# A change to a kernel

A Trainium2 kernel in raw Bass. Each change is traced through the code before it is run; then its result is given, and at the end why.

## The inputs

The reference program's inputs, by name, type and shape:

~~~text
L0_attn_hidden_states: float32 [1, 4096, 256]
L0_attn_Wq: float32 [256, 256]
L0_attn_bq: float32 [256]
L0_attn_Wk: float32 [256, 256]
L0_attn_bk: float32 [256]
L0_attn_Wv: float32 [256, 256]
L0_attn_bv: float32 [256]
L0_attn_Wo: float32 [256, 256]
L0_attn_bo: float32 [256]
L0_attn_rel_W: float32 [3, 512]
L0_attn_rel_b: float32 [3]
L0_attn_logical_bias: float32 [16, 3]
L0_attn_gate_W: float32 [16, 256]
L0_attn_gate_b: float32 [16]
L0_ffn_Wg: float32 [256, 8]
L0_ffn_W1: float32 [8, 256, 1024]
L0_ffn_b1: float32 [8, 1024]
L0_ffn_W2: float32 [8, 1024, 256]
L0_ffn_b2: float32 [8, 256]
~~~

## The kernel

This version passes the check below. Parts that the changes do not touch are left out, as marked.

~~~python
from contextlib import ExitStack
import concourse.bass as bass
from concourse import mybir
F32 = mybir.dt.float32
F16 = mybir.dt.float16
U32 = mybir.dt.uint32
I32 = mybir.dt.int32
ALU = mybir.AluOpType
ACT = mybir.ActivationFunctionType
AX = mybir.AxisListType
P = 128
S, D, H, HD = 4096, 256, 16, 16
NT = S // P
# ... lines 14 to 16 left out
NB, BI = 8, 8
IS = P // 2
PARTS = 4
JU = 512
UNITS = S // JU
# ... lines 22 to 25 left out
E, F, TOP = 8, 1024, 2
FT = F // P
TB = 512
# ... lines 29 to 38 stand in the diff
PAIRN = PAIRS * MXU
MX_RING = 3
AHEAD = 16
# ... lines 42 to 66 left out
def identity_into(nc, pool, t, zeroed, made):
    nc.gpsimd.memset(t, 0.0).then_inc(zeroed, 1)
    pool.wait_ge(zeroed, 1)
    nc.gpsimd.affine_select(out=t, in_=t, compare_op=ALU.not_equal, fill=1.0, base=0,
                            pattern=[[-1, P]], channel_multiplier=1).then_inc(made, 1)
def project_inputs(nc, kst, vp, hidden, wqT, bq, wkT, bk, wvT, bv, relT, rel_b, lbT, gwT, gate_b,
                   q_dram, c_dram, const_dram, dj_dram):
    with ExitStack() as ctx:
        def sb(name, shape, dt=F32):
            return ctx.enter_context(nc.sbuf_tensor("a_" + name, shape, dt))
        def sem(name):
            return ctx.enter_context(nc.semaphore("a_" + name))
        ps = ctx.enter_context(nc.psum_tensor("a_ps", [P, 8, 512], F32))
# ... lines 80 to 107 left out
        x_in = [sem(f"x_in{q}") for q in range(4)]
        w_in, zeroed, ident_made, ones_made = (sem(n) for n in ("w_in", "zeroed", "ident_made", "ones_made"))
        dve_step, q_scaled = sem("dve_step"), sem("q_scaled")
        var_done, std_done, xn_done, wts_done = (sem(n) for n in ("var_done", "std_done", "xn_done", "wts_done"))
        pe_job, act_job, dve_job, hi_done = sem("pe_job"), sem("act_job"), sem("dve_job"), sem("hi_done")
        dj_out = [sem("dj_out0"), sem("dj_out1")]
        ez_done, consts_done, c_done = sem("ez_done"), sem("consts_done"), sem("c_done")
        stored = sem("stored")
        k_filled = {2: sem("k_filled2"), 3: sem("k_filled3")}
# ... lines 117 to 135 left out
        def _(sp):
            for q in range(4):
                sp.dma_start(x[:, 8 * q:8 * q + 8, :],
                             hidden.rearrange("o (t p) d -> (o p) t d", p=P)[:, 8 * q:8 * q + 8, :]).then_inc(x_in[q], 16)
# ... lines 140 to 274 left out
        def _(act):
# ... lines 276 to 293 left out
            def job(n):
# ... lines 295 to 307 left out
                if kind == "T":
                    nc.scalar.copy(xnT[:, j % 2, (j // 2) * 512:(j // 2) * 512 + 512], ps[:, n % 8, :]).then_inc(act_job, 1)
                if kind == "DJ":
                    if j >= 2:
                        act.wait_ge(dj_out[j % 2], 16 * (j // 2))
                    nc.scalar.copy(dj32[:, j % 2, :], ps[0:4, n % 8, :]).then_inc(act_job, 1)
# ... lines 314 to 328 left out
            for n in range(done, len(kinds)):
                if kinds[n] == ("DJ", 0):
                    act.wait_ge(dve_job, dve_before(n))
                    nc.scalar.activation(gate[:, :, :], g[:, :, 0:H], ACT.Exp, scale=-1.0).then_inc(ez_done, 1)
                job(n)
        @block.tensor
        def _(pe):
            pe.wait_ge(ident_made, 1)
            for n, (kind, j) in enumerate(kinds):
# ... lines 338 to 340 left out
                if kind == "T":
                    c, tb = j % 2, j // 2
                    pe.wait_ge(xn_done, 4 * tb + 4)
# ... lines 344 to 376 left out
def attend(nc, kst, vp, dj_dram, q_dram, c_dram, const_dram, m_dram, att_dram, xs_dram):
    with ExitStack() as ctx:
        def sb(name, shape, dt=F32):
            return ctx.enter_context(nc.sbuf_tensor("b_" + name, shape, dt))
        def sem(name):
            return ctx.enter_context(nc.semaphore("b_" + name))
# ... lines 383 to 397 left out
        rhi = sb("rhi", [P, 4, JU], F16)
        rlo = sb("rlo", [P, 4, JU], F16)
        mxp = sb("mxp", [P, H, MXU])
        mrow = sb("mrow", [P, H])
        m16 = sb("m16", [P, H], F16)
# ... lines 403 to 409 stand in the diff
                 "d_ready", "e_ready", "sum_ready", "ln_ready", "r_ready", "hi_ready", "lo_ready",
                 "r_in0", "r_in1",
                 "acc_read", "o_turned", "att_step", "att_made", "att_out", "sp_waited", "pool_waited", "zeros_made", "zero_out")
        s = {n: sem(n) for n in names}
# ... lines 414 to 421 left out
        def sp_dj(sp, u):
            sp.dma_start(dj[:, u].rearrange("p n j -> p (n j)"),
                         dj_dram[u].rearrange("(k n) j -> k (n j)", k=2).unsqueeze(1).broadcast_to([2, IS, 2 * JU])).then_inc(s[f"dj_in{min(u // 2, 1)}"], 16)
        def sp_consts(sp, x, par):
# ... lines 426 to 434 left out
            sp.dma_start(bound[:, par],
                         const_dram[bass.ds(x, 1)].rearrange("o p n -> (o p) n")[:, 4:4 + H]).then_inc(s[f"const_in{par}"], 16)
# ... lines 437 to 453 left out
        def sp_m_in(sp, x, par):
            sp.wait_ge(s["m_out"], 16 * x + 16)
            waited(sp)
            for side in range(2):
# ... lines 458 to 466 stand in the diff
            sp.wait_ge(s["cval_zeroed"], 1)
            for x in range(2):
                sp_consts(sp, x, x)
            for u in range(2):
                sp_dj(sp, u)
            sp_q(sp, 1, 1, 1)
# ... lines 473 to 479 stand in the diff
                sp_r(sp, 0, 0, side, range(3))
            sp_m_out(sp, 0)
            sp_m_in(sp, 0, 0)
            def chunk(c, par, nth, last, slot4):
                more = not last and not (isinstance(c, int) and c + 2 >= NT)
                for u in range(UNITS):
                    for step, (side, parts) in enumerate(((0, (0, 1)), (0, (2,)), (1, (0,)), (1, (1, 2)))):
# ... lines 487 to 489 left out
                        if u + 1 < UNITS:
# ... lines 491 to 494 left out
                            sp_m_out(sp, c + 1)
                        if u == M_UNIT and step == 2 and not last:
# ... lines 497 to 504 stand in the diff
                        sp_consts(sp, c + 2, par)
# ... lines 506 to 512 stand in the diff
                pool.wait_ge(s["m_in"], 32 * (x + 1))
                if not (isinstance(x, int) and x < 2):
                    pool.wait_ge(s["scores_ready"], STEPS * (x - 1))
            nc.gpsimd.tensor_tensor(cm[:, par, half],
                                    cval[:, par, :, half:H:2].unsqueeze(3).broadcast_to([P, NB, PAIRS, BI]),
                                    eye[:, :].unsqueeze(1).unsqueeze(1).broadcast_to([P, NB, PAIRS, BI]),
                                    ALU.mult).then_inc(s["c_made"], 1)
        def pool_sum(pool, x, g):
            n = 16 * x + g
            pool.wait_ge(s["e_ready"], n + 1)
            nc.gpsimd.tensor_tensor(ex[:, g % 2, 0], ex[:, g % 2, 0], ex[:, g % 2, 1], ALU.add).then_inc(s["sum_ready"], 1)
        def pool_parts(pool, x, g):
            u, n = g // 2, 16 * x + g
            pool.wait_ge(s["r_ready"], n + 1)
            if not (isinstance(x, int) and x == 0 and u < 2):
                pool.wait_ge(s[f"r_in{u % 2}"], 96 * (UNITS // 2 * x + u // 2))
# ... lines 529 to 532 left out
            nc.gpsimd.tensor_tensor(rlo[:, slot], ex[:, g % 2, 0], rhi[:, slot], ALU.subtract).then_inc(s["lo_ready"], 1)
        @block.gpsimd
        def _(pool):
# ... lines 536 to 542 stand in the diff
                pool.wait_ge(s["eye_made"], n + 1)
                nc.gpsimd.affine_select(out=eye[:, :], in_=eye[:, :], compare_op=ALU.not_equal, fill=1.0,
                                        base=-row, pattern=[[-PARTS, BI]], channel_multiplier=1).then_inc(s["eye_made"], 1)
# ... lines 546 to 565 left out
        def act_r_exp(act, x, n):
# ... lines 567 to 570 left out
            nc.scalar.activation(ex[:, k].rearrange("p n j -> p (n j)"), dl[:, k].rearrange("p n j -> p (n j)"),
                                 ACT.Exp).then_inc(s["e_ready"], 1)
        def act_r_inv(act, x, n):
# ... lines 574 to 577 left out
            nc.scalar.activation(ex[:, k, 0], ex[:, k, 0], ACT.Exp, scale=-1.0).then_inc(s["r_ready"], 1)
        @block.scalar
        def _(act):
# ... lines 581 to 584 left out
            def chunk(c, par, nth, last, slot4):
                for jt in range(NT):
                    for half in range(2):
                        act.wait_ge(s["scores_ready"], STEPS * c + 2 * jt + half + 1)
                        nc.scalar.activation(pr[:, jt % 2, half, :], sc[:, half].rearrange("p a b -> p (a b)"),
                                             ACT.Exp).then_inc(s["p_ready"], 1)
# ... lines 591 to 596 left out
        def dve_d(dve, x, par, nth, g, n):
            u, side = g // 2, g % 2
            if g == 0 and n == 0:
                dve.wait_ge(s[f"const_in{par}"], 80 * nth)
# ... lines 601 to 610 left out
        def dve_m(dve, x, par, nth):
            dve.wait_ge(s["mx_used"], 2 * PAIRN * (x + 1))
            nc.vector.tensor_reduce(mrow[:, :], mxp[:, :, :], AX.X, ALU.max).then_inc(s["m_step"], 1)
# ... lines 614 to 616 left out
            nc.vector.scalar_tensor_tensor(out=m16[:, :], in0=mrow[:, :], scalar=-1.0, in1=bound[:, par],
                                           op0=ALU.mult, op1=ALU.subtract).then_inc(s["m_neg"], 1)
# ... lines 619 to 622 left out
        def dve_out(dve, c):
            dve.wait_ge(s["o_turned"], c + 1)
            t = mx[:, OUT_BANK, :].rearrange("p (g w) -> p g w", w=32)
            nc.vector.reciprocal(rl[:, :], t[:, :, HD]).then_inc(s["att_step"], 1)
            dve.wait_ge(s["att_step"], c + 1)
            dve.wait_ge(s["att_out"], 16 * c + 16)
            nc.vector.tensor_tensor(att[:, :, :], t[:, :, 0:HD], rl[:, :].unsqueeze(2).broadcast_to([P, H, HD]),
                                    ALU.mult).then_inc(s["att_made"], 1)
# ... lines 631 to 670 left out
        def pe_relation(pe, c, par, jt, half):
# ... lines 672 to 674 left out
            if jt % 4 == 0 and half == 0:
                pe.wait_ge(s[f"r_in{u % 2}"], 96 * (UNITS // 2 * c + u // 2 + 1))
# ... lines 677 to 701 left out
        def pe_pair(pe, x, par, nth, slot4, n, bank):
            pair, j0 = n // MXU, n % MXU * 512
            if n == 0:
                pe.wait_ge(s[f"q_in{par}"], 32 * nth)
# ... lines 706 to 737 left out
        def _(pe):
# ... lines 739 to 746 left out
            def chunk(c, par, nth, last, slot4):
                more = not last and not (isinstance(c, int) and c + 2 >= NT)
                for jt in range(NT):
# ... lines 750 to 753 left out
                    pe_step_pair(pe, c, par, nth, slot4, jt, 0, last, more)
                    pe_pv(pe, c, jt)
                    pe_step_pair(pe, c, par, nth, slot4, jt, 1, last, more)
                    if jt == OUT_AT:
# ... lines 758 to 764 stand in the diff
        def sem(name):
# ... lines 766 to 777 stand in the diff
        ident = sb("ident", [P, P])
        earlier = sb("earlier", [P, P])
# ... lines 780 to 784 left out
        lg = sb("lg", [P, NT, E])
        top = sb("top", [P, NT, 8])
        topi = sb("topi", [P, NT, 8], U32)
# ... lines 788 to 796 stand in the diff
        here = sb("here", [P, E])
        base = sb("base", [P, E])
        steps8 = sb("steps8", [P, 8])
        cmp = sb("cmp", [P, E, 8])
        below = sb("below", [P, E, E])
        nblk = sb("nblk", [P, E])
        first_blk = sb("first_blk", [P, E])
        slot = sb("slot", [P, NT, E])
        slot_r = sb("slot_r", [P, TOP, NT, E])
        pos_f = sb("pos_f", [P, TOP, NT])
        pos = sb("pos", [P, TOP, NT], U32)
        blk_cmp = sb("blk_cmp", [1, NBLK, E])
        blk_f = sb("blk_f", [1, NBLK])
        blk_s = sb("blk_s", [1, NBLK, E])
# ... lines 811 to 834 stand in the diff
            s[f"h_in{q}"] = sem(f"h_in{q}")
# ... lines 836 to 843 stand in the diff
            return sp.value_load(blk_r[0:1, b:b + 1], min_val=0, max_val=ROOMS - 1)
# ... lines 845 to 850 stand in the diff
        def fetch_first(sp, b):
            par = b % 2
            e = sp.value_load(blk_e[0:1, b:b + 1], min_val=0, max_val=E - 1)
            if b >= 1:
                sp.wait_ge(s["w1_lo"], b)
            if b >= 4:
                sp.wait_ge(s["relu_done"], FT * (b - 3))
            sp.dma_start(w1r[:, :].rearrange("p (c f) -> p c f", c=KC),
                         w1[bass.ds(e, 1)].rearrange("o (c p) f -> p (o c) f", p=P)).then_inc(s[f"w1_in{par}"], 16)
            sp.dma_start(b1b[:, b % 4], b1[bass.ds(e, 1)].rearrange("o (p f) -> (o p) f", f=FT)).then_inc(s[f"w1_in{par}"], 16)
        def fetch_second(sp, b):
            par = b % 2
            e = sp.value_load(blk_e[0:1, b:b + 1], min_val=0, max_val=E - 1)
            if b >= 1:
                sp.wait_ge(s["w2_lo"], b)
            if b >= 4:
# ... lines 867 to 876 stand in the diff
                             (wgs[:, :, :], wg.rearrange("(c p) n -> p c n", p=P)),
                             (bob[:, :], bo.partition_broadcast(P))):
                sp.dma_start(dst, src).then_inc(s["w_in"], 16)
            for q in range(4):
# ... lines 881 to 914 stand in the diff
            pool.wait_ge(s["ones_made"], 2)
            nc.gpsimd.affine_select(out=earlier[:, :], in_=ones[:, :], compare_op=ALU.is_gt, fill=0.0, base=0,
                                    pattern=[[1, P]], channel_multiplier=-1).then_inc(s["tri_made"], 1)
            pool.wait_ge(s["w_in"], 16 * N_W)
            for t in range(0, NT, 4):
                if t % 8 == 0:
                    pool.wait_ge(s[f"h_in{t // 8}"], 16)
                nc.gpsimd.tensor_tensor(x1[:, t:t + 4, :], x1[:, t:t + 4, :],
                                        bob[:, :].unsqueeze(1).broadcast_to([P, 4, D]), ALU.add).then_inc(s["bias_added"], 1)
            for t in range(NT):
# ... lines 925 to 950 stand in the diff
                t = GT * g + 2 * j
                dve.wait_ge(s["projected"], 2 * g + j + 1)
                nc.vector.tensor_tensor(x1[:, t:t + 2, :], x1[:, t:t + 2, :], ps[:, 2 + j, :].rearrange("p (t d) -> p t d", t=2),
                                        ALU.add).then_inc(s["x1_added"], 1)
        def variances(dve, g, links):
            tiles = range(GT * g, GT * g + GT)
            for j in range(2):
                dve.wait_ge(s["x1_added"], 2 * g + j + 1)
                for t in tiles[2 * j:2 * j + 2]:
                    links(nc.vector.bn_stats(stats[:, t], x1[:, t]), t == tiles[-1])
            for t in tiles:
                links(nc.vector.bn_aggr(mv[:, t], stats[:, t]), t == tiles[-1])
            nc.vector.tensor_scalar(rstd[:, GT * g:GT * g + GT], mv[:, GT * g:GT * g + GT, 1], EPS, None,
                                    ALU.add).then_inc(s["var_done"], 1)
        def normalise(dve, g, links):
            dve.wait_ge(s["std_done"], g + 1)
            links(nc.vector.reciprocal(rstd[:, GT * g:GT * g + GT], std[:, GT * g:GT * g + GT]), True)
            for t in range(GT * g, GT * g + GT):
# ... lines 969 to 975 stand in the diff
            nc.vector.tensor_tensor(below[:, :, :], iota_f[:, 0:E].unsqueeze(2).broadcast_to([P, E, E]),
                                    iota_f[:, 0:E].unsqueeze(1).broadcast_to([P, E, E]), ALU.is_gt).then_inc(s["base_made"], 1)
            dve.wait_ge(s["base_made"], 3)
        def choose(dve, g, links):
            tiles = slice(GT * g, GT * g + GT)
            dve.wait_ge(s["gated"], g + 1)
            nc.vector.tensor_copy(lg[:, tiles, :], ps[:, 6, 0:GT * E].rearrange("p (t e) -> p t e", e=E)).then_inc(s["lg_read"], 1)
            dve.wait_ge(s["lg_read"], g + 1)
            for t in range(GT * g, GT * g + GT):
                nc.vector.max(out=top[:, t], in_=lg[:, t]).then_inc(s["top_done"], 1)
# ... lines 986 to 992 stand in the diff
            for r in range(TOP):
                links(nc.vector.tensor_tensor(chosen[:, r, tiles], experts_b, topf[:, tiles, r:r + 1].broadcast_to([P, GT, E]),
                                              ALU.is_equal), r == TOP - 1)
            links(nc.vector.tensor_tensor(mask[:, tiles, :], chosen[:, 0, tiles], chosen[:, 1, tiles], ALU.add), True)
            if g == 0:
                dve.wait_ge(s["ones_made"], 2)
            nc.vector.tensor_reduce(here[:, :], mask[:, tiles, :].rearrange("p t e -> p e t"), AX.X, ALU.add).then_inc(s["mask_made"], 1)
            dve.wait_ge(s["mask_made"], 2 * g + 1)
            nc.vector.tensor_tensor(seen[:, g + 1], seen[:, g], here[:, :], ALU.add).then_inc(s["mask_made"], 1)
            dve.wait_ge(s["mask_made"], 2 * g + 2)
        def place(dve, g, links):
            tiles = slice(GT * g, GT * g + GT)
            dve.wait_ge(s["ranked"], g + 1)
            nc.vector.tensor_tensor(slot[:, tiles, :], ps[:, 7, 0:GT * E].rearrange("p (t e) -> p t e", e=E),
                                    base[:, :].unsqueeze(1).broadcast_to([P, GT, E]), ALU.add).then_inc(s["rank_read"], 1)
            dve.wait_ge(s["rank_read"], g + 1)
# ... lines 1009 to 1012 left out
            nc.vector.tensor_copy(pos[:, :, tiles], pos_f[:, :, tiles]).then_inc(s["pos_made"], 1)
        def blocks(dve, links):
            dve.wait_ge(s["totals_done"], 1)
# ... lines 1016 to 1024 left out
            links(nc.vector.tensor_reduce(blk_f[:, :], blk_cmp[:, :, :], AX.X, ALU.add), False)
            links(nc.vector.tensor_tensor(blk_s[:, :, :], blk_cmp[:, :, :], first, ALU.mult), True)
            links(nc.vector.tensor_reduce(blk_i[:, :], blk_s[:, :, :], AX.X, ALU.max), False)
            links(nc.vector.tensor_scalar(blk_f[:, :], blk_f[:, :], -1.0, None, ALU.add), True)
            nc.vector.tensor_copy(blk_e[:, :], blk_f[:, :]).then_inc(s["blk_made"], 1)
            links(nc.vector.tensor_tensor(blk_i[:, :], iota_f[0:1, :], blk_i[:, :], ALU.subtract), True)
# ... lines 1031 to 1053 stand in the diff
                                        ALU.subtract).then_inc(s["x_lo"], 1)
        def split_h(dve, b, f):
            n = b * FT + f
            dve.wait_ge(s["relu_done"], n + 1)
            nc.vector.tensor_copy(hT[:, b % 2, 0, f], h32[:, n % 2]).then_inc(s["h_split"], 1)
            dve.wait_ge(s["h_split"], 2 * n + 1)
            nc.vector.tensor_tensor(hT[:, b % 2, 1, f], h32[:, n % 2], hT[:, b % 2, 0, f],
                                    ALU.subtract).then_inc(s["h_split"], 1)
        def add_bias(dve, b, t):
            par, nth = b % 2, b // 2
# ... lines 1064 to 1073 stand in the diff
            def links(ins, wait):
                chain[0] += 1
                ins.then_inc(s["dve_step"], 1)
                if wait:
                    dve.wait_ge(s["dve_step"], chain[0])
            constants(dve, links)
            for step in range(GROUPS + 2):
                if step < GROUPS:
                    add_projection(dve, step)
                    variances(dve, step, links)
                if 1 <= step <= GROUPS:
                    choose(dve, step - 1, links)
                if step < GROUPS:
                    normalise(dve, step, links)
# ... lines 1088 to 1095 stand in the diff
                for i in range(BT):
                    if b < NBLK:
                        if b >= 2 and i == 0:
                            dve.wait_ge(s["down_done"], BT * (b - 1))
                        for f in range(i * FT // BT, (i + 1) * FT // BT):
                            split_h(dve, b, f)
                    if b + 1 < NBLK and i == 2:
# ... lines 1103 to 1119 stand in the diff
            for c in range(KC):
                act.wait_ge(s["x_turned"], KC * b + c + 1)
                nc.scalar.copy(xT[:, b % 2, 0, c], ps[:, 6 + c, :]).then_inc(s["x_hi"], 1)
        @block.scalar
        def _(act):
            for step in range(GROUPS + 1):
                if step < GROUPS:
                    for c in range(KC):
                        act.wait_ge(s["a_turned"], 2 * step + c + 1)
                        nc.scalar.copy(aT[:, c, step * TB:step * TB + TB], ps[:, c, :]).then_inc(s["aT_act"], 1)
                if step >= 1:
                    g = step - 1
# ... lines 1132 to 1145 stand in the diff
                    act.wait_ge(s["up_done"], n + 1)
                    if n >= 2:
                        act.wait_ge(s["h_split"], 2 * (n - 1))
                    nc.scalar.activation(h32[:, n % 2], ps[:, n % 4, :], ACT.Relu, bias=b1b[:, b % 4, f:f + 1]).then_inc(
                        s["relu_done"], 1)
                    if f == 1 and b + 1 < NBLK:
                        if b >= 1:
                            act.wait_ge(s["up_done"], FT * b)
                        split_hi(act, b + 1, w1r, w1p, "w1_in", "w1_hi")
                    if f == 3:
# ... lines 1156 to 1163 stand in the diff
            if g:
                pe.wait_ge(s["aT_act"], KC * g)
            for c in range(KC):
                for t in range(GT):
                    ins = pe.transpose(ps[:, c, t * P:t * P + P], a[:, GT * g + t, c * P:c * P + P], ident[:, :])
                ins.then_inc(s["a_turned"], 1)
        def project(pe, g):
            pe.wait_ge(s["aT_act"], KC * g + KC)
            if g:
                pe.wait_ge(s["x1_added"], 2 * g)
# ... lines 1174 to 1180 left out
        def turn_normalised(pe, g):
            pe.wait_ge(s["xn_done"], GT * g + GT)
            if g:
                pe.wait_ge(s["xnT_done"], KC * g)
# ... lines 1185 to 1188 left out
        def gate(pe, g):
            pe.wait_ge(s["xnT_done"], KC * g + KC)
            if g:
                pe.wait_ge(s["lg_read"], g)
# ... lines 1193 to 1197 left out
            ins.then_inc(s["gated"], 1)
        def rank(pe, g):
            pe.wait_ge(s["mask_made"], 2 * g + 2)
            if g:
                pe.wait_ge(s["rank_read"], g)
            tiles = slice(GT * g, GT * g + GT)
# ... lines 1204 to 1212 left out
            ins.then_inc(s["ranked"], 1)
        def turn_x(pe, b):
            pe.wait_ge(s[f"x_in{b % 2}"], 16 * (b // 2) + 16)
            if b >= 1:
                pe.wait_ge(s["x_lo"], KC * b)
            for c in range(KC):
                for t in range(BT):
                    ins = pe.transpose(ps[:, 6 + c, t * P:t * P + P], xb[:, b % 2, t, c * P:c * P + P], ident[:, :])
                ins.then_inc(s["x_turned"], 1)
        parts = ((0, 0), (1, 0), (0, 1))
        def up(pe, b, f):
# ... lines 1224 to 1226 left out
            for c in range(KC):
                for wp, xp in parts:
                    ins = pe.matmul(ps[:, n % 4, :], w1p[:, b % 2, wp, c, f:F:FT], xT[:, b % 2, xp, c],
                                    start=(c == 0 and wp == 0 and xp == 0), stop=(c == KC - 1 and xp == 1))
            ins.then_inc(s["up_done"], 1)
# ... lines 1232 to 1238 stand in the diff
                                    w2p[:, b % 2, wp, f, :], start=(f == 0 and hp == 0 and wp == 0),
                                    stop=(f == FT - 1 and wp == 1))
            ins.then_inc(s["down_done"], 1)
        @block.tensor
        def _(pe):
# ... lines 1244 to 1257 left out
            pe.matmul(ps[:, 0, 0:E], ones[:, :], seen[:, GROUPS, :], start=True, stop=True).then_inc(s["totals_done"], 1)
            pe.wait_ge(s["lg_read"], GROUPS)
            pe.wait_ge(s["rank_read"], GROUPS)
            turn_x(pe, 0)
            pe.wait_ge(s["blk_made"], 2)
            for b in range(NBLK + 1):
                for i in range(BT):
                    if b < NBLK:
                        if i == 0:
                            pe.wait_ge(s["w1_lo"], b + 1)
                            pe.wait_ge(s["x_lo"], KC * (b + 1))
# ... lines 1269 to 1272 left out
                    if b > 0:
                        if i == 0:
                            pe.wait_ge(s["w2_lo"], b)
                            pe.wait_ge(s["h_split"], 2 * FT * b)
                        down(pe, b - 1, i)
def preln_attention_moe_kernel(nc, hidden, wqT, bq, wkT, bk, wvT, bv, woT, bo, relT, rel_b, lbT, gwT, gate_b,
                               wg, w1, b1, w2, b2, out):
    with ExitStack() as ctx:
        def dram(name, shape, dt=F32):
            return nc.dram_tensor(name, shape, dt, kind="Internal").ap()
        q_dram = dram("q_parts", (NT, 2, 2, HD, PAIRS, P), F16)
        c_dram = dram("c_values", (2, 2 * NB, 2, BI, NT, H), F16)
        dj_dram = dram("key_logits", (UNITS, 4, JU))
# ... lines 1286 to 1300 stand in the diff
        ("L0_attn_gate_W", True), ("L0_attn_gate_b", False), ("L0_ffn_Wg", False), ("L0_ffn_W1", False),
        ("L0_ffn_b1", False), ("L0_ffn_W2", False), ("L0_ffn_b2", False)]
def kernel(**inputs):
# ... lines 1304 to 1318 left out
~~~

## The check

Each version is built for the chip and then run in the instruction-level simulator with its race detector on. The run must end, and the outputs must be finite and agree with the reference within bounds. A version can fail by a data race, a semaphore race, a deadlock, NaN or inf, wrong values, a read of memory that it has not written, or a refusal by the build. The simulator fills memory that was never written with NaN and refuses most reads of bytes that still belong to an earlier tile. The race detector takes semaphore waits and drains, with what follows from them, as order. Queue order serves between TensorE's matmuls and transposes, except in the row-tile case below; on another engine it does not order a compute instruction's write after an earlier compute instruction's read, whatever the distance. It also counts as data races, when nothing orders them, two engines on one PSUM bank and 32-partition quadrant, reads included; two matmuls from different row tiles of one tiling mode into one bank and quadrant; and two Pool instructions in which different Q7 cores both read or both write the same 16 partitions, the cores being counted from each operand's start partition. A wait on an engine's compute instruction covers its earlier compute instructions. Most reads of SBUF or PSUM bytes last written under another tensor's name are refused, padding included.

## Change 1, to the kernel above

~~~diff
--- before.py
+++ after.py
@@ -29,10 +29,15 @@
 BT = TB // P
 NBLK = (TOP * S - E) // TB + E
 EB = S // TB
-ZR = 9
+DX = D + 2
+ZR = 2
+NOBODY = 1.0e6
+LOGIT_MAX = 87.0
 ROOMS = E * EB + EB
+ZP = ROOMS * TB // (NT * 8 * ZR)
 GT = 4
 GROUPS = NT // GT
+BR = 3
 EPS = 1e-5
 EXP_MAX = 43.0
 MXU = S // 512
@@ -403,7 +408,7 @@
         oT = sb("oT", [P, 4, P])
         rl = sb("rl", [P, H])
         att = sb("att", [P, H, HD])
-        zeros = sb("zeros", [P, D])
+        blank = sb("blank", [P, DX])
         names = ("zeroed", "ident_made", "eye_made", "cval_zeroed", "ones_made", "att_zeroed",
                  "q_in0", "q_in1", "m_out", "m_in", "dj_in0", "dj_in1", "const_in0", "const_in1", "cval_in0", "cval_in1", "c_made",
                  "scores_ready", "relation_done", "p_ready", "pv_done", "mx_ready", "mx_used", "m_step", "m_neg",
@@ -458,9 +463,9 @@
                 row = IS * side + PARTS - 1
                 sp.dma_start(cval[row:IS * side + IS // 2:PARTS, par],
                              m_dram.rearrange("(s b i) h -> s i b h", s=2, b=NB)[side]).then_inc(s["m_in"], 16)
-        def sp_zero(sp, c):
-            sp.dma_start(xs_dram.rearrange("(n p t) d -> n p t d", n=NT, p=P)[bass.ds(c, 1)].rearrange("o p t d -> (o p) t d"),
-                         zeros[:, :].unsqueeze(1).broadcast_to([P, ZR, D])).then_inc(s["zero_out"], 16)
+        def sp_blank(sp, c, u):
+            sp.dma_start(xs_dram.rearrange("(n u p t) d -> n u p t d", n=NT, u=UNITS, t=ZR)[bass.ds(c, 1), u].rearrange("o p t d -> (o p) t d"),
+                         blank[0:ZP].unsqueeze(1).broadcast_to([ZP, ZR, DX])).then_inc(s["zero_out"], 16)
         @block.sync
         def _(sp):
             sp_q(sp, 0, 0, 0)
@@ -473,7 +478,7 @@
             for u in range(2, UNITS):
                 sp_dj(sp, u)
             sp.wait_ge(s["att_zeroed"], 1)
-            sp.wait_ge(s["zeros_made"], 1)
+            sp.wait_ge(s["zeros_made"], 2)
             sp.dma_start(att_dram[0], att[:, :, :].rearrange("p h w -> p (h w)")).then_inc(s["att_out"], 16)
             sp.wait_ge(s["ones_made"], 1)
             for side in range(2):
@@ -497,8 +502,7 @@
                             sp_m_in(sp, c + 1, 1 - par)
                     if u == 1:
                         sp_att(sp, c)
-                    if u == 4:
-                        sp_zero(sp, c)
+                    sp_blank(sp, c, u)
                     if u == 2 and more:
                         sp_q(sp, c + 2, par, (slot4 + 2) % QR)
                     if u + 1 == UNITS and more:
@@ -506,7 +510,7 @@
             in_chunks(sp, chunk)
             sp_att(sp, NT)
             sp.wait_ge(s["att_out"], 16 * NT + 32)
-            sp.wait_ge(s["zero_out"], 16 * NT)
+            sp.wait_ge(s["zero_out"], 16 * NT * UNITS)
         def pool_c(pool, x, par, nth, half):
             if half == 0:
                 pool.wait_ge(s[f"cval_in{par}"], 96 * nth)
@@ -536,7 +540,9 @@
             identity_into(nc, pool, ident[:, :], s["zeroed"], s["ident_made"])
             nc.gpsimd.memset(cval[:, :, :, :], 0.0).then_inc(s["cval_zeroed"], 1)
             nc.gpsimd.memset(att[:, :, :], 0.0).then_inc(s["att_zeroed"], 1)
-            nc.gpsimd.memset(zeros[:, :], 0.0).then_inc(s["zeros_made"], 1)
+            nc.gpsimd.memset(blank[:, :], 0.0).then_inc(s["zeros_made"], 1)
+            pool.wait_ge(s["zeros_made"], 1)
+            nc.gpsimd.memset(blank[:, D:D + 1], NOBODY).then_inc(s["zeros_made"], 1)
             nc.gpsimd.memset(eye[:, :], 0.0).then_inc(s["eye_made"], 1)
             first_rows = [32 * m + part for m in range(4) for part in range(PARTS) if part < PARTS - 1 or m % 2 == 0]
             for n, row in enumerate(first_rows):
@@ -758,7 +764,7 @@
                         pe_out(pe, c, 2 * PAIRN * NT if last else 2 * PAIRN * c + START + 4 * jt + 2)
             in_chunks(pe, chunk)
             pe_out(pe, NT, 2 * PAIRN * NT)
-def experts(nc, hidden, woT, bo, wg, w1, b1, w2, b2, att_dram, xs_dram, ys_dram, out):
+def experts(nc, hidden, woT, bo, wg, w1, b1, w2, b2, att_dram, xs_dram, sum_dram, out):
     with ExitStack() as ctx:
         def sb(name, shape, dt=F32):
             return ctx.enter_context(nc.sbuf_tensor("c_" + name, shape, dt))
@@ -766,12 +772,13 @@
             return ctx.enter_context(nc.semaphore("c_" + name))
         ps = ctx.enter_context(nc.psum_tensor("c_ps", [P, 8, 512], F32))
         x1 = sb("x1", [P, NT, D])
-        a_room = sb("a", [P, NT * D])
-        a = a_room[:, :].rearrange("p (t d) -> p t d", t=NT)
-        hT = a_room[:, :].bitcast(F16).rearrange("p (o v f t) -> p o v f t", o=2, v=2, f=FT)
+        a_room = sb("a", [P, NT * DX])
+        a_rows = a_room[:, :].rearrange("p (t d) -> p t d", t=NT)
+        a = a_rows[:, :, 0:D]
+        b_rows = sb("b", [P, BR * GT, DX])
+        hT = a_room[:, 0:NT * D].bitcast(F16).rearrange("p (o v f t) -> p o v f t", o=2, v=2, f=FT)
         aT_room = sb("aT", [P, KC * S])
         aT = aT_room[:, :].rearrange("p (c s) -> p c s", c=KC)
-        picked = (aT_room[:, :].rearrange("p (t d) -> p t d", t=NT), a)
         wo = sb("wo", [P, KC, D])
         wgs = sb("wgs", [P, KC, E])
         bob = sb("bob", [P, D])
@@ -788,9 +795,12 @@
         topf = sb("topf", [P, NT, TOP])
         iota_i = sb("iota_i", [P, NBLK], I32)
         iota_f = sb("iota_f", [P, NBLK])
-        diff = sb("diff", [P, NT])
-        e_diff = sb("e_diff", [P, NT])
-        pw = sb("pw", [P, TOP, NT])
+        token_i = sb("token_i", [P, NT], I32)
+        spare_i = sb("spare_i", [P, BT], I32)
+        spare = sb("spare", [P, BT])
+        row_token = sb("row_token", [P, 4, BT], U32)
+        row_logit = sb("row_logit", [P, 4, BT])
+        row_w = sb("row_w", [P, 4, BT])
         chosen = sb("chosen", [P, TOP, NT, E])
         mask = sb("mask", [P, NT, E])
         seen = sb("seen", [P, GROUPS + 1, E])
@@ -811,24 +821,22 @@
         blk_i = sb("blk_i", [1, NBLK])
         blk_e = sb("blk_e", [1, NBLK], I32)
         blk_r = sb("blk_r", [1, NBLK], I32)
-        shift = sb("shift", [P, E])
-        back = sb("back", [P, TOP, NT], U32)
         w1r = sb("w1r", [P, KC * F])
         w2r = sb("w2r", [P, FT * D])
         w1p = sb("w1p", [P, 2, 2, KC, F], F16)
         w2p = sb("w2p", [P, 2, 2, FT, D], F16)
         b1b = sb("b1b", [P, 4, FT])
         b2b = sb("b2b", [P, 4, D])
-        xb = sb("xb", [P, 2, BT, D])
+        xb = sb("xb", [P, 2, BT, DX])
         xT = sb("xT", [P, 2, 2, KC, TB], F16)
         h32 = sb("h32", [P, 2, TB])
         y = sb("y", [P, 2, BT, D])
         names = ("w_in", "ident_made", "iota_made", "consts", "ones_made", "tri_made", "dve_step", "bias_added", "base_made",
                  "a_turned", "aT_act", "projected", "x1_added", "var_done", "std_done", "xn_done", "xn_turned",
-                 "xnT_done", "gated", "lg_read", "top_done", "diff_made", "exp_done", "mask_made", "ranked", "rank_read",
-                 "pos_made", "back_made", "totals_done", "blk_made", "xs_out", "x_turned", "x_hi", "x_lo",
+                 "xnT_done", "gated", "lg_read", "top_done", "diff_made", "tokens_made", "rows_twice", "mask_made", "ranked", "rank_read",
+                 "pos_made", "totals_done", "blk_made", "xs_out", "x_turned", "x_hi", "x_lo",
                  "w1_hi", "w1_lo", "w2_hi", "w2_lo", "up_done", "relu_done", "h_split", "down_done", "y_done",
-                 "added", "stored")
+                 "row_kept", "row_exp", "row_sum", "w_made", "y_sum", "sums_in", "stored")
         s = {n: sem(n) for n in names}
         for q in range(4):
             s[f"a_in{q}"] = sem(f"a_in{q}")
@@ -836,8 +844,6 @@
         for par in range(2):
             for n in ("w1_in", "w2_in", "x_in", "y_out"):
                 s[f"{n}{par}"] = sem(f"{n}{par}")
-        for g in range(GROUPS):
-            s[f"picked_in{g}"] = sem(f"picked_in{g}")
         N_W = 3
         block = ctx.enter_context(nc.Block())
         def room(sp, b):
@@ -845,6 +851,7 @@
         def fetch_x(sp, b):
             if b >= 2:
                 sp.wait_ge(s["x_turned"], KC * (b - 1))
+                sp.wait_ge(s["row_kept"], 2 * (b - 1))
             sp.dma_start(xb[:, b % 2].rearrange("p t d -> p (t d)"),
                          xs_dram.rearrange("(n p t) d -> n p (t d)", p=P, t=BT)[bass.ds(room(sp, b), 1)].rearrange("o p x -> (o p) x")
                          ).then_inc(s[f"x_in{b % 2}"], 16)
@@ -867,10 +874,6 @@
                 sp.wait_ge(s["y_done"], BT * (b - 3))
             sp.dma_start(w2r[:, :], w2[bass.ds(e, 1)].rearrange("o (p f) d -> (o p) (f d)", f=FT)).then_inc(s[f"w2_in{par}"], 16)
             sp.dma_start(b2b[:, b % 4], b2[bass.ds(e, 1)].broadcast_to([P, D])).then_inc(s[f"w2_in{par}"], 16)
-        def store(sp, b):
-            sp.wait_ge(s["y_done"], BT * (b + 1))
-            sp.dma_start(ys_dram[b * TB:b * TB + TB].rearrange("(p t) d -> p (t d)", t=BT),
-                         y[:, b % 2].rearrange("p t d -> p (t d)")).then_inc(s[f"y_out{b % 2}"], 16)
         @block.sync
         def _(sp):
             for dst, src in ((wo[:, :, :], woT.rearrange("(c p) n -> p c n", p=P)),
@@ -881,34 +884,48 @@
                 t = slice(8 * q, 8 * q + 8)
                 sp.dma_start(a[:, t, :], att_dram.rearrange("t p d -> p t d")[:, t, :]).then_inc(s[f"a_in{q}"], 16)
                 sp.dma_start(x1[:, t, :], hidden.rearrange("o (t p) d -> (o p) t d", p=P)[:, t, :]).then_inc(s[f"h_in{q}"], 16)
+            for q in range(4):
+                t = slice(8 * q, 8 * q + 8)
+                sp.wait_ge(s["x1_added"], 4 * q + 4)
+                sp.dma_start(sum_dram[0:S].rearrange("(t p) d -> p t d", p=P)[:, t, :], x1[:, t, :]).then_inc(s["sums_in"], 16)
+            sp.dma_start(sum_dram[S:S + TB].rearrange("(p t) d -> p t d", t=BT), x1[:, 0:BT, :]).then_inc(s["sums_in"], 16)
             sp.wait_ge(s["blk_made"], 2)
             fetch_first(sp, 0)
             fetch_second(sp, 0)
             sp.wait_ge(s["xs_out"], 16 * TOP * NT)
-            for b in range(NBLK + 3):
+            for b in range(NBLK + 1):
                 if b < NBLK:
                     fetch_x(sp, b)
                 if 1 <= b < NBLK:
                     fetch_first(sp, b)
-                if 2 <= b <= NBLK:
+                if b >= 2:
                     fetch_second(sp, b - 1)
-                if b >= 3:
-                    store(sp, b - 3)
-            for g in range(GROUPS):
-                t = slice(g * GT, g * GT + GT)
-                sp.wait_ge(s["added"], TOP * GT * (g + 1))
-                sp.dma_start(out.rearrange("o (t p) d -> (o p) t d", p=P)[:, t, :], x1[:, t, :]).then_inc(s["stored"], 16)
-            sp.wait_ge(s["stored"], 16 * GROUPS)
+            for par in range(2):
+                sp.wait_ge(s[f"y_out{par}"], 16 * BT * ((NBLK + 1 - par) // 2))
+            sp.dma_start(out.rearrange("o (p t) d -> (o p) (t d)", p=P),
+                         sum_dram[0:S].rearrange("(p t) d -> p (t d)", p=P)).then_inc(s["stored"], 16)
+            sp.wait_ge(s["stored"], 16)
         def split_lo(eng, unit, b, raw, parts, hi, lo):
             eng.wait_ge(s[hi], b + 1)
             unit.tensor_tensor(parts[:, b % 2, 1].rearrange("p a b -> p (a b)"), raw[:, :],
                                     parts[:, b % 2, 0].rearrange("p a b -> p (a b)"), ALU.subtract).then_inc(s[lo], 1)
+        def add_rows(pool, b):
+            if b >= 1:
+                pool.wait_ge(s[f"y_out{(b - 1) % 2}"], 16 * BT * ((b - 1) // 2 + 1))
+            pool.wait_ge(s["row_kept"], 2 * (b + 1))
+            for t in range(BT):
+                pool.wait_ge(s["y_done"], BT * b + t + 1)
+                nc.gpsimd.indirect_dma_start(
+                    out=sum_dram, out_offset=bass.IndirectOffsetOnAxis(ap=row_token[:, b % 4, t:t + 1], axis=0),
+                    in_=y[:, b % 2, t, :], in_offset=None, compute_op=ALU.add).then_inc(s[f"y_out{b % 2}"], 16)
         @block.gpsimd
         def _(pool):
             nc.gpsimd.memset(ident[:, :], 0.0).then_inc(s["consts"], 1)
             nc.gpsimd.memset(ones[:, :], 1.0).then_inc(s["ones_made"], 1)
             nc.gpsimd.memset(seen[:, 0, :], 0.0).then_inc(s["ones_made"], 1)
             nc.gpsimd.iota(iota_i[:, :], pattern=[[1, NBLK]], base=0, channel_multiplier=0).then_inc(s["iota_made"], 1)
+            nc.gpsimd.iota(token_i[:, :], pattern=[[P, NT]], base=0, channel_multiplier=1).then_inc(s["iota_made"], 1)
+            nc.gpsimd.iota(spare_i[:, :], pattern=[[1, BT]], base=S, channel_multiplier=BT).then_inc(s["iota_made"], 1)
             pool.wait_ge(s["consts"], 1)
             nc.gpsimd.affine_select(out=ident[:, :], in_=ident[:, :], compare_op=ALU.not_equal, fill=1.0, base=0,
                                     pattern=[[-1, P]], channel_multiplier=1).then_inc(s["ident_made"], 1)
@@ -925,26 +942,23 @@
                 if t % GT == 0:
                     pool.wait_ge(s["xn_done"], t + GT)
                     pool.wait_ge(s["pos_made"], t // GT + 1)
+                    pool.wait_ge(s["diff_made"], 2 * (t // GT + 1))
+                    pool.wait_ge(s["rows_twice"], t // GT + 1)
                 for r in range(TOP):
                     nc.gpsimd.indirect_dma_start(
                         out=xs_dram, out_offset=bass.IndirectOffsetOnAxis(ap=pos[:, r, t:t + 1], axis=0),
-                        in_=a[:, t, :], in_offset=None).then_inc(s["xs_out"], 16)
+                        in_=b_rows[:, t % (BR * GT), :] if r else a_rows[:, t, :], in_offset=None).then_inc(s["xs_out"], 16)
+            pool.wait_ge(s["sums_in"], 16 * 5)
             for b in range(NBLK):
                 if b + 1 < NBLK:
                     if b == 0:
                         pool.wait_ge(s["w1_lo"], 1)
                     split_lo(pool, nc.gpsimd, b + 1, w1r, w1p, "w1_hi", "w1_lo")
                 split_lo(pool, nc.gpsimd, b, w2r, w2p, "w2_hi", "w2_lo")
-            pool.wait_ge(s["back_made"], 1)
-            pool.wait_ge(s["down_done"], BT * NBLK)
-            pool.wait_ge(s["y_out0"], 16 * ((NBLK + 1) // 2))
-            pool.wait_ge(s["y_out1"], 16 * (NBLK // 2))
-            for t in range(NT):
-                for r in range(TOP):
-                    nc.gpsimd.indirect_dma_start(
-                        out=picked[r][:, t, :], out_offset=None, in_=ys_dram,
-                        in_offset=bass.IndirectOffsetOnAxis(ap=back[:, r, t:t + 1], axis=0)).then_inc(
-                            s[f"picked_in{t // GT}"], 16)
+                if b >= 2:
+                    add_rows(pool, b - 2)
+            for b in (NBLK - 2, NBLK - 1):
+                add_rows(pool, b)
         def add_projection(dve, g):
             dve.wait_ge(s["bias_added"], g + 1)
             for j in range(2):
@@ -969,7 +983,9 @@
                 nc.vector.tensor_scalar(a[:, t], x1[:, t], mv[:, t, 0:1], rstd[:, t:t + 1], ALU.subtract,
                                         ALU.mult).then_inc(s["xn_done"], 1)
         def constants(dve, links):
-            dve.wait_ge(s["iota_made"], 1)
+            dve.wait_ge(s["iota_made"], 3)
+            nc.vector.tensor_copy(a_rows[:, :, D], token_i[:, :]).then_inc(s["tokens_made"], 1)
+            links(nc.vector.tensor_copy(spare[:, :], spare_i[:, :]), False)
             links(nc.vector.tensor_copy(iota_f[:, :], iota_i[:, :]), True)
             nc.vector.tensor_scalar(base[:, :], iota_f[:, 0:E], float(S), None, ALU.mult).then_inc(s["base_made"], 1)
             nc.vector.tensor_scalar(steps8[:, :], iota_f[:, 0:8], float(TB), None, ALU.mult).then_inc(s["base_made"], 1)
@@ -986,7 +1002,11 @@
             dve.wait_ge(s["top_done"], 2 * GT * g + GT)
             for t in range(GT * g, GT * g + GT):
                 nc.vector.max_index(topi[:, t], top[:, t], lg[:, t]).then_inc(s["top_done"], 1)
-            nc.vector.tensor_tensor(diff[:, tiles], top[:, tiles, 1], top[:, tiles, 0], ALU.subtract).then_inc(s["diff_made"], 1)
+            nc.vector.tensor_tensor(a_rows[:, tiles, D + 1], top[:, tiles, 1], top[:, tiles, 0], ALU.subtract).then_inc(s["diff_made"], 1)
+            if g >= BR:
+                dve.wait_ge(s["xs_out"], 16 * TOP * GT * (g - BR + 1))
+            twice = slice(GT * (g % BR), GT * (g % BR) + GT)
+            nc.vector.tensor_tensor(b_rows[:, twice, D + 1], top[:, tiles, 0], top[:, tiles, 1], ALU.subtract).then_inc(s["diff_made"], 1)
             dve.wait_ge(s["top_done"], 2 * GT * g + 2 * GT)
             links(nc.vector.tensor_copy(topf[:, tiles, :], topi[:, tiles, 0:TOP]), True)
             experts_b = iota_f[:, 0:E].unsqueeze(1).broadcast_to([P, GT, E])
@@ -1031,23 +1051,17 @@
             links(nc.vector.scalar_tensor_tensor(out=blk_i[:, :], in0=blk_f[:, :], scalar=float(EB), in1=blk_i[:, :],
                                                  op0=ALU.mult, op1=ALU.add), True)
             nc.vector.tensor_copy(blk_r[:, :], blk_i[:, :]).then_inc(s["blk_made"], 1)
-        def shares(dve, links):
-            dve.wait_ge(s["exp_done"], 1)
-            links(nc.vector.tensor_scalar(diff[:, :], e_diff[:, :], 1.0, None, ALU.add), True)
-            links(nc.vector.reciprocal(pw[:, 0], diff[:, :]), True)
-            links(nc.vector.tensor_tensor(pw[:, 1], e_diff[:, :], pw[:, 0], ALU.mult), True)
-        def places_back(dve, links):
-            links(nc.vector.scalar_tensor_tensor(out=shift[:, :], in0=first_blk[:, :], scalar=float(TB), in1=base[:, :],
-                                                 op0=ALU.mult, op1=ALU.subtract), True)
-            for r in range(TOP):
-                links(nc.vector.tensor_tensor(slot_r[:, r], chosen[:, r], shift[:, :].unsqueeze(1).broadcast_to([P, NT, E]),
-                                              ALU.mult), r == TOP - 1)
-            for r in range(TOP):
-                links(nc.vector.tensor_reduce(diff[:, :] if r else e_diff[:, :], slot_r[:, r], AX.X, ALU.add), r == TOP - 1)
-            for r in range(TOP):
-                links(nc.vector.tensor_tensor(pos_f[:, r], pos_f[:, r], diff[:, :] if r else e_diff[:, :], ALU.add), r == TOP - 1)
-            nc.vector.tensor_copy(back[:, :, :], pos_f[:, :, :]).then_inc(s["back_made"], 1)
+        def keep_rows(dve, b):
+            dve.wait_ge(s[f"x_in{b % 2}"], 16 * (b // 2) + 16)
+            nc.vector.tensor_tensor(row_token[:, b % 4], xb[:, b % 2, :, D], spare[:, :], ALU.min).then_inc(s["row_kept"], 1)
+            nc.vector.tensor_scalar(row_logit[:, b % 4], xb[:, b % 2, :, D + 1], LOGIT_MAX, None, ALU.min).then_inc(s["row_kept"], 1)
+        def weigh_rows(dve, b):
+            dve.wait_ge(s["row_exp"], b + 1)
+            nc.vector.tensor_scalar(row_w[:, b % 4], row_w[:, b % 4], 1.0, None, ALU.add).then_inc(s["row_sum"], 1)
+            dve.wait_ge(s["row_sum"], b + 1)
+            nc.vector.reciprocal(row_w[:, b % 4], row_w[:, b % 4]).then_inc(s["w_made"], 1)
         def split_x(dve, b):
+            keep_rows(dve, b)
             for c in range(KC):
                 dve.wait_ge(s["x_hi"], KC * b + c + 1)
                 nc.vector.tensor_tensor(xT[:, b % 2, 1, c], ps[:, 6 + c, :], xT[:, b % 2, 0, c],
@@ -1064,10 +1078,11 @@
             if t == 0:
                 dve.wait_ge(s[f"w2_in{par}"], 32 * nth + 32)
                 if nth:
-                    dve.wait_ge(s[f"y_out{par}"], 16 * nth)
+                    dve.wait_ge(s[f"y_out{par}"], 16 * BT * nth)
+                weigh_rows(dve, b)
             d = BT * b + t
             dve.wait_ge(s["down_done"], d + 1)
-            nc.vector.tensor_tensor(y[:, par, t], ps[:, 4 + d % 2, 0:D], b2b[:, b % 4], ALU.add).then_inc(s["y_done"], 1)
+            nc.vector.tensor_tensor(y[:, par, t], ps[:, 4 + d % 2, 0:D], b2b[:, b % 4], ALU.add).then_inc(s["y_sum"], 1)
         @block.vector
         def _(dve):
             chain = [0]
@@ -1088,8 +1103,6 @@
                 if step >= 2:
                     place(dve, step - 2, links)
             blocks(dve, links)
-            shares(dve, links)
-            places_back(dve, links)
             split_lo(dve, nc.vector, 0, w1r, w1p, "w1_hi", "w1_lo")
             split_x(dve, 0)
             for b in range(NBLK + 1):
@@ -1103,17 +1116,16 @@
                         split_x(dve, b + 1)
                     if b > 0:
                         add_bias(dve, b - 1, i)
-            for g in range(GROUPS):
-                dve.wait_ge(s[f"picked_in{g}"], 16 * TOP * GT)
-                for r in range(TOP):
-                    if r:
-                        dve.wait_ge(s["added"], TOP * GT * g + GT)
-                    for t in range(g * GT, g * GT + GT):
-                        nc.vector.scalar_tensor_tensor(out=x1[:, t], in0=picked[r][:, t], scalar=pw[:, r, t:t + 1],
-                                                       in1=x1[:, t], op0=ALU.mult, op1=ALU.add).then_inc(s["added"], 1)
         def split_hi(act, b, raw, parts, arrived, hi):
             act.wait_ge(s[f"{arrived}{b % 2}"], 32 * (b // 2) + 32)
             nc.scalar.copy(parts[:, b % 2, 0].rearrange("p a b -> p (a b)"), raw[:, :]).then_inc(s[hi], 1)
+        def row_exp(act, b):
+            act.wait_ge(s["row_kept"], 2 * (b + 1))
+            nc.scalar.activation(row_w[:, b % 4], row_logit[:, b % 4], ACT.Exp).then_inc(s["row_exp"], 1)
+        def scale_rows(act, b, t):
+            act.wait_ge(s["w_made"], b + 1)
+            act.wait_ge(s["y_sum"], BT * b + t + 1)
+            nc.scalar.activation(y[:, b % 2, t], y[:, b % 2, t], ACT.Copy, scale=row_w[:, b % 4, t:t + 1]).then_inc(s["y_done"], 1)
         def take_x(act, b):
             if b >= 2:
                 act.wait_ge(s["up_done"], FT * (b - 1))
@@ -1132,14 +1144,20 @@
                     for c in range(KC):
                         act.wait_ge(s["xn_turned"], 2 * g + c + 1)
                         nc.scalar.copy(aT[:, c, g * TB:g * TB + TB], ps[:, 4 + c, :]).then_inc(s["xnT_done"], 1)
+                    if g == 0:
+                        act.wait_ge(s["tokens_made"], 1)
+                    if g >= BR:
+                        act.wait_ge(s["xs_out"], 16 * TOP * GT * (g - BR + 1))
+                    act.wait_ge(s["xn_done"], GT * g + GT)
+                    nc.scalar.copy(b_rows[:, GT * (g % BR):GT * (g % BR) + GT, 0:D + 1],
+                                   a_rows[:, GT * g:GT * g + GT, 0:D + 1]).then_inc(s["rows_twice"], 1)
                 if step < GROUPS:
                     act.wait_ge(s["var_done"], step + 1)
                     nc.scalar.activation(std[:, GT * step:GT * step + GT], rstd[:, GT * step:GT * step + GT],
                                          ACT.Sqrt).then_inc(s["std_done"], 1)
-            act.wait_ge(s["diff_made"], GROUPS)
-            nc.scalar.activation(e_diff[:, :], diff[:, :], ACT.Exp).then_inc(s["exp_done"], 1)
             split_hi(act, 0, w1r, w1p, "w1_in", "w1_hi")
             take_x(act, 0)
+            row_exp(act, 0)
             for b in range(NBLK):
                 for f in range(FT):
                     n = b * FT + f
@@ -1156,8 +1174,16 @@
                         if b >= 2:
                             act.wait_ge(s["down_done"], BT * (b - 1))
                         split_hi(act, b, w2r, w2p, "w2_in", "w2_hi")
+                    if f == 1 and b >= 2:
+                        scale_rows(act, b - 2, BT - 1)
+                    if f % 2 and f > 1 and b >= 1:
+                        scale_rows(act, b - 1, f // 2 - 1)
                 if b + 1 < NBLK:
                     take_x(act, b + 1)
+                    row_exp(act, b + 1)
+            scale_rows(act, NBLK - 2, BT - 1)
+            for t in range(BT):
+                scale_rows(act, NBLK - 1, t)
         def turn_attention(pe, g):
             if g % 2 == 0:
                 pe.wait_ge(s[f"a_in{g // 2}"], 16)
@@ -1232,7 +1258,7 @@
         def down(pe, b, t):
             d = BT * b + t
             if d >= 2:
-                pe.wait_ge(s["y_done"], d - 1)
+                pe.wait_ge(s["y_sum"], d - 1)
             for f in range(FT):
                 for hp, wp in parts:
                     ins = pe.matmul(ps[:, 4 + d % 2, 0:D], hT[:, b % 2, hp, f, t * P:t * P + P],
@@ -1286,15 +1312,15 @@
         const_dram = dram("query_consts", (NT, P, H + 4))
         m_dram = dram("row_bounds", (P, H), F16)
         att_dram = dram("attention_out", (NT + 1, P, D))
-        xs_dram = dram("expert_tokens", (ROOMS * TB, D))
+        xs_dram = dram("expert_tokens", (ROOMS * TB, DX))
         with ExitStack() as attention:
             kst = attention.enter_context(nc.sbuf_tensor("kst", [P, PAIRS, S], F16))
             vp = attention.enter_context(nc.sbuf_tensor("vp", [P, NT, VPAD], F32))
             project_inputs(nc, kst, vp, hidden, wqT, bq, wkT, bk, wvT, bv, relT, rel_b, lbT, gwT, gate_b,
                            q_dram, c_dram, const_dram, dj_dram)
             attend(nc, kst, vp, dj_dram, q_dram, c_dram, const_dram, m_dram, att_dram, xs_dram)
-        ys_dram = dram("expert_results", (NBLK * TB, D))
-        experts(nc, hidden, woT, bo, wg, w1, b1, w2, b2, att_dram[1:NT + 1], xs_dram, ys_dram, out)
+        sum_dram = dram("sums", (S + TB, D))
+        experts(nc, hidden, woT, bo, wg, w1, b1, w2, b2, att_dram[1:NT + 1], xs_dram, sum_dram, out)
 _INS = [("L0_attn_hidden_states", False), ("L0_attn_Wq", True), ("L0_attn_bq", False), ("L0_attn_Wk", True),
         ("L0_attn_bk", False), ("L0_attn_Wv", True), ("L0_attn_bv", False), ("L0_attn_Wo", True),
         ("L0_attn_bo", False), ("L0_attn_rel_W", True), ("L0_attn_rel_b", False), ("L0_attn_logical_bias", True),
~~~

### Trace

1. The diff, in order.
 - Constants: DX=258, ZR=2, NOBODY, LOGIT_MAX, ZP=72, BR=3.
 - `attend`: `zeros` becomes `blank` [P,258]. `sp_zero` becomes `sp_blank`, run for each unit; `zeros_made` goes to 2 and `zero_out` to 16·NT·UNITS.
 - `experts`, buffers: rows of 258 in `a_room`, new `b_rows`, token and logit columns D and D+1, `row_token`, `row_logit`, `row_w`. `picked`, `pw`, `back` and `shift` are gone.
 - SP: copies x1 to `sum_dram` (`sums_in`), drops `store`, ends with one copy to `out`.
 - Pool: two more iotas, scatters from `a_rows` or `b_rows`, `add_rows` with accumulating scatters (`y_out{par}`, 64 per block).
 - DVE: `choose` writes both logit differences; `keep_rows`, `weigh_rows`; `add_bias` increments `y_sum`.
 - ACT: copies `b_rows` (`rows_twice`), then `row_exp`, and, inside the f loop, `scale_rows` (`y_done`).
 - PE: `down` waits on `y_sum`.

2. Blanking. ROOMS = 72, so there are 36864 rows; 32·8·72·2 = 36864. `blank[0:ZP]` has 72 partitions and the DRAM view gives p=72. The second memset of column D waits on `zeros_made` 1, and SP waits for 2. The final count is 16·256 = 4096, the sum of 256 DMAs. This part closes.

3. Space in `experts`, per partition, in bytes.
 - x1 32768, a 33024, b 12384, aT 32768: 110944.
 - wo, wgs, bob 3136; ident and earlier 1024; lg, top, topi 3072; topf 256; iotas 184; new small tensors 352: 118968.
 - chosen, mask, seen 3360; here, base, steps8 96; cmp and below 512; nblk and first_blk 64; slot and slot_r 3072; pos_f and pos 512; blk_* 1840: 128424.
 - w1r, w2r 16384; w1p, w2p 32768; b1b 128; b2b 4096; xb 8256; xT 8192; h32 4096; y 8192: 210536.
 - The left-out declarations hold at least ones, stats, mv, std and rstd. At the usual shapes that is about 1792, giving 212328 against about 208 KiB. It fits narrowly, but those lines are unprinted, so this is not fully closed.

4. Index values. Is a blank row's token in range? Column D holds 1e6, and `ALU.min` with `spare` = S+4p+t gives at most 4607; `sum_dram` has 4608 rows. Real tokens stay below 4096. One block belongs to one expert, so real tokens are distinct within it, and the spare rows are distinct too. The Trainium skill's page on DMA asks for unique scatter indices within one DMA, and this holds. Different blocks can share a token; `add_rows(b)` waits for `y_out{(b-1)%2}` ≥ 64·((b-1)//2+1), the full count of the block before.

5. `sum_dram` initialisation. SP waits for `x1_added` 4, 8, 12, 16 (two per group of 4 tiles), and Pool waits for `sums_in` 80 = 5 DMAs. The final copy waits for `y_out0` ≥ 64·12 and `y_out1` ≥ 64·11, which match the 12 even and 11 odd blocks.

6. Reuse of `b_rows`. At g=3, ACT and DVE wait for `xs_out` ≥ 16·2·4·1 = 128, the count of group 0's eight DMAs. Can other increments supply it? Pool issues group 1 after `pos_made` 2 with no wait on `xs_out`. `place(1)` runs at DVE step 3 and `choose(3)` at step 4, so group 1 may be in flight too. The Trainium skill's page on DMA states that with several DMAs in flight on one semaphore, a partial count may be filled by later DMAs. This is a real weakness: a possible semaphore race, and with it a possible overwrite of `b_rows` still being read. Whether it is reported depends on how completions on the Pool queue are treated.

7. Does that stage stall? For g=3 the wait needs group 0's scatters: `place(0)` at step 2, `diff_made` 2 and `rows_twice` 1 at step 1. For g=7 it needs groups 0 to 4, and `place(4)` ran at step 6. There is no stall.

8. Slots of four. `keep_rows(b+1)` overwrites the slot of b-3. `add_bias(b-1, 0)` earlier on DVE waited for `y_out` of block b-3, which covers the scatters and their `y_done`. For b=3, `add_bias(2,0)` waits for `y_out0` ≥ 64 before `keep_rows(4)`. Closed. Weights: 1/(1+exp(other−own)) is right for both choices.

9. ACT order in block b. Relu runs for f=0..7, with these insertions:
 - f=1: `scale_rows(act, b - 2, BT - 1)` if b≥2.
 - f=3, 5, 7: `scale_rows(act, b - 1, f // 2 - 1)`, which is t=0, 1, 2, if b≥1.
 - `take_x(act, b + 1)` stands after the whole f loop.
 `scale_rows` waits for `y_sum` ≥ BT·b'+t+1 before it increments `y_done`.

10. DVE order in block b, for each i: `split_h` for f=2i and 2i+1; at i==2 `split_x(dve, b + 1)`; then `add_bias(dve, b - 1, i)`. So `add_bias(b-1, 2)` comes after `split_x(b+1)`, which waits for `x_hi` ≥ KC·(b+1)+c+1.

11. First trip, b=0. ACT has no `scale_rows`, finishes f=7 and runs `take_x(1)`; `x_hi` reaches 4. DVE at i=2 waits for `x_hi` 3 and 4 and goes on.

12. Second trip, b=1.
 - f=3 waits for `y_sum` ≥ 1: DVE gives it at i=0, after `split_h` 0 and 1.
 - f=5 waits for `y_sum` ≥ 2: given at i=1, after f=2 and 3.
 - f=7: relu n=15 waits for `h_split` ≥ 28, met once `split_h` of f=5 is done at i=2. Then `scale_rows(0, 2)` waits for `y_sum` ≥ 3.
 - DVE at i=2, after f=4 and 5, enters `split_x(2)` and waits for `x_hi` ≥ 5. `x_hi` is 4; only `take_x(2)` raises it.
 - `take_x(2)` stands behind ACT's blocked `scale_rows(0, 2)`, and the third `y_sum` increment stands behind DVE's blocked `split_x(2)`.

13. Could another source break the cycle? `y_sum` is incremented only in `add_bias`, `x_hi` only in `take_x`. Each engine's instructions are issued in order and a wait holds those after it. PE may finish `down(0,2)`, but that raises only `down_done`. The removed code had no ACT wait on results of `add_bias` inside the f loop, so the cycle is new. It does not depend on data or timing.

14. Remaining: `down` on `y_sum` ≥ d-1 still frees the PSUM bank after its reader. `hT` reuses `a_room` after full `xs_out`. These close.

15. Weighing. The cycle of ACT and DVE in block 1 is certain on every schedule. The partial `xs_out` wait is met earlier in time and is a credible rival, but rests on how its increments are judged. The narrow space sum is a lesser risk. The forecast is that the run stops with ACT waiting for `y_sum` 3 and DVE waiting for `x_hi` 5.

Verdict before the run: it deadlocks (chance of passing: 2 in 100).

### Result

The version failed with a semaphore race.

~~~text
SemaphoreRace: Activation (I-74027) waits for semaphore $199 c_xs_out >= 128, which can be met by Pool (I-71482) (incremented it to 16), Pool (I-71485) (incremented it to 32), Pool (I-71488) (incremented it to 48), Pool (I-71491) (incremented it to 64), Pool (I-71494) (incremented it to 80), Pool (I-71497) (incremented it to 96), Pool (I-71500) (incremented it to 112), Pool (I-71503) (incremented it to 128) and also by Pool (I-71510) (incremented it to 144), Pool (I-71513) (incremented it to 160), Pool (I-71516) (incremented it to 176), Pool (I-71519) (incremented it to 192), Pool (I-71522) (incremented it to 208), Pool (I-71525) (incremented it to 224), Pool (I-71528) (incremented it to 240), Pool (I-71531) (incremented it to 256): on hardware the wait may pass after either.
~~~

## Trying a fix

Step 6 found it: `c_xs_out` >= 128 on Activation can be met by group 0 (to 128) or by group 1's increments (144 to 256). Each `b_rows` slot needs its own semaphore, also for the DVE wait. The steps 9 to 12 deadlock still stands, so it is mended too.

~~~diff
--- before.py
+++ after.py
@@ -835,5 +835,5 @@
                  "a_turned", "aT_act", "projected", "x1_added", "var_done", "std_done", "xn_done", "xn_turned",
                  "xnT_done", "gated", "lg_read", "top_done", "diff_made", "tokens_made", "rows_twice", "mask_made", "ranked", "rank_read",
-                 "pos_made", "totals_done", "blk_made", "xs_out", "x_turned", "x_hi", "x_lo",
+                 "pos_made", "totals_done", "blk_made", "x_turned", "x_hi", "x_lo",
                  "w1_hi", "w1_lo", "w2_hi", "w2_lo", "up_done", "relu_done", "h_split", "down_done", "y_done",
                  "row_kept", "row_exp", "row_sum", "w_made", "y_sum", "sums_in", "stored")
@@ -845,4 +845,6 @@
             for n in ("w1_in", "w2_in", "x_in", "y_out"):
                 s[f"{n}{par}"] = sem(f"{n}{par}")
+        for k in range(BR):
+            s[f"xs_out{k}"] = sem(f"xs_out{k}")
         N_W = 3
         block = ctx.enter_context(nc.Block())
@@ -893,5 +895,6 @@
             fetch_first(sp, 0)
             fetch_second(sp, 0)
-            sp.wait_ge(s["xs_out"], 16 * TOP * NT)
+            for k in range(BR):
+                sp.wait_ge(s[f"xs_out{k}"], 16 * TOP * GT * ((GROUPS - k + BR - 1) // BR))
             for b in range(NBLK + 1):
                 if b < NBLK:
@@ -948,5 +951,6 @@
                     nc.gpsimd.indirect_dma_start(
                         out=xs_dram, out_offset=bass.IndirectOffsetOnAxis(ap=pos[:, r, t:t + 1], axis=0),
-                        in_=b_rows[:, t % (BR * GT), :] if r else a_rows[:, t, :], in_offset=None).then_inc(s["xs_out"], 16)
+                        in_=b_rows[:, t % (BR * GT), :] if r else a_rows[:, t, :], in_offset=None).then_inc(
+                            s[f"xs_out{t // GT % BR}"], 16)
             pool.wait_ge(s["sums_in"], 16 * 5)
             for b in range(NBLK):
@@ -1005,5 +1009,5 @@
             nc.vector.tensor_tensor(a_rows[:, tiles, D + 1], top[:, tiles, 1], top[:, tiles, 0], ALU.subtract).then_inc(s["diff_made"], 1)
             if g >= BR:
-                dve.wait_ge(s["xs_out"], 16 * TOP * GT * (g - BR + 1))
+                dve.wait_ge(s[f"xs_out{g % BR}"], 16 * TOP * GT * (g // BR))
             twice = slice(GT * (g % BR), GT * (g % BR) + GT)
             nc.vector.tensor_tensor(b_rows[:, twice, D + 1], top[:, tiles, 0], top[:, tiles, 1], ALU.subtract).then_inc(s["diff_made"], 1)
@@ -1148,5 +1152,5 @@
                         act.wait_ge(s["tokens_made"], 1)
                     if g >= BR:
-                        act.wait_ge(s["xs_out"], 16 * TOP * GT * (g - BR + 1))
+                        act.wait_ge(s[f"xs_out{g % BR}"], 16 * TOP * GT * (g // BR))
                     act.wait_ge(s["xn_done"], GT * g + GT)
                     nc.scalar.copy(b_rows[:, GT * (g % BR):GT * (g % BR) + GT, 0:D + 1],
@@ -1176,11 +1180,13 @@
                         split_hi(act, b, w2r, w2p, "w2_in", "w2_hi")
                     if f == 1 and b >= 2:
-                        scale_rows(act, b - 2, BT - 1)
-                    if f % 2 and f > 1 and b >= 1:
+                        for t in (BT - 2, BT - 1):
+                            scale_rows(act, b - 2, t)
+                    if f in (3, 5) and b >= 1:
                         scale_rows(act, b - 1, f // 2 - 1)
                 if b + 1 < NBLK:
                     take_x(act, b + 1)
                     row_exp(act, b + 1)
-            scale_rows(act, NBLK - 2, BT - 1)
+            for t in (BT - 2, BT - 1):
+                scale_rows(act, NBLK - 2, t)
             for t in range(BT):
                 scale_rows(act, NBLK - 1, t)
~~~

Group g's scatters follow both waits on slot g % 3, so no later increment can fill them; SP's totals are 384, 384 and 256. Tile 2's scaling moves to f=1 two blocks on, so `take_x(b + 1)` no longer waits behind `split_x(b + 1)`, and `y_done` still rises in tile order. Two more semaphores are needed. The main risk is a further fault in the accumulating scatters or in left-out lines. Chance of passing: 77 in 100.

The patched version passed the check.

The run confirms the patched version as a whole (it was not run on a chip). It cures the race; the f-loop hunk was not tested alone, so the deadlock's cure rests on reading. The change is kept: Pool reaches `add_rows(pool, b - 2)` only after ACT's `w2_hi` of block b at f=3, and tile 2 of block b-2 is now scaled before that, at f=1. "Each `b_rows` slot needs its own semaphore" is too strong: a Pool wait on `xs_out` between groups would also serve, losing their overlap.

## Why change 1 failed

The rule is in the Trainium skill's page on DMA: sixteen engines finish independently, so DMAs in flight on one semaphore can reach a threshold before the earliest has landed. Before the change SP's wait for the full total, `16 * TOP * NT`, was the one wait on `xs_out`, and no partial count was read.

A chip could be harmed too: ACT or DVE could overwrite `b_rows` while a group 0 scatter still reads it, sending wrong rows to `xs_dram` (not run).

The trace in hindsight. Step 15 went wrong. Step 6 had found the exact fault, but step 15 set it aside because it "rests on how its increments are judged". That was left unchecked although the check's own list names a semaphore race as a failure, and the DMA page denies that partial counts identify a DMA. The race detector judges what order permits, so no unlucky timing is needed. The g=3 wait also stands in the projection stage, long before block 1 of the expert loop, so it is met first.

The cycle of steps 12 and 13 holds on a recount, but the failing run did not report it, and no run tried the race's repair without the f-loop hunk. The patched version does not have the cycle: `if f in (3, 5) and b >= 1:` scales only t=0 and 1 of block b-1, and t=2 moves to f=1 of the next block, where t=3 already was.

To carry over. Where code waits for a partial count of DMA completions, look at each increment on that semaphore that the wait does not count. It is safe if it is ordered after the wait, or after the increments that the wait counts. If it is ordered after neither, report that race ahead of a certain deadlock that stands later in the program.
